# Cross-attention, mixture of experts and six local-attention transformer layers

A Trainium2 kernel in raw Bass, and a series of changes to it. Each change is traced through the code, then its result is given.

The kernel records instructions for the tensor, scalar, vector, pool and sync engines into five `Queue` objects and plays each one on its engine at the end. Sixteen tiles of 128 tokens pass through two of the three calls of `run` (the call between them takes the experts), where every stage carries a lag, so different tiles are in different stages within one step. The first run computes a cross-attention block and the routing, whose rows are scattered to DRAM, worked on by sixteen experts and gathered back; the second run computes another cross-attention block and six layers of attention and feed-forward. Work buffers in SBUF and PSUM come from `Ring` objects, whose `take` hands over the marks of the last use. Order between instructions comes from `Mark` values on semaphores, which the queues wait for.

## The inputs

The reference program's inputs, by name, type and shape:

~~~text
x: float32 [32, 64, 128]
ctx_768: float32 [32, 64, 96]
L0_xattn_Wq: float32 [128, 1024]
L0_xattn_Wk: float32 [96, 1024]
L0_xattn_Wv: float32 [96, 1024]
L0_xattn_Wo: float32 [1024, 128]
L0_xattn_bo: float32 [128]
L0_ffn_Wg: float32 [128, 16]
L0_ffn_bg: float32 [16]
L0_ffn_W1: float32 [16, 128, 512]
L0_ffn_b1: float32 [16, 512]
L0_ffn_W2: float32 [16, 512, 128]
L0_ffn_b2: float32 [16, 128]
L1_xattn_Wq: float32 [128, 128]
L1_xattn_Wk: float32 [128, 96]
L1_xattn_Wv: float32 [128, 96]
L1_xattn_Wo: float32 [128, 128]
L1_xattn_bo: float32 [128]
L1_ffn_Wqkv: float32 [6, 128, 3072]
L1_ffn_q_scale: float32 [6, 64]
L1_ffn_k_scale: float32 [6, 64]
L1_ffn_Wo: float32 [6, 1024, 128]
L1_ffn_ln_g: float32 [6, 128]
L1_ffn_ln_b: float32 [6, 128]
L1_ffn_W1: float32 [6, 128, 682]
L1_ffn_b1: float32 [6, 682]
L1_ffn_W2: float32 [6, 341, 128]
L1_ffn_b2: float32 [6, 128]
~~~

## The kernel

This version passes the check below. Parts that the changes do not touch are left out, as marked.

~~~python
from contextlib import ExitStack
import numpy as np
import concourse.bass as bass
from concourse import mybir
F32 = mybir.dt.float32
BF16 = mybir.dt.bfloat16
I32 = mybir.dt.int32
ALU = mybir.AluOpType
ACT = mybir.ActivationFunctionType
AX_X = mybir.AxisListType.X
P = 128
D = 128
BATCH, SEQ = 32, 64
TILES = BATCH * SEQ // P
CTX_D = 96
HEADS, HEAD_D = 16, 64
INNER = HEADS * HEAD_D
PAIRS = HEADS // 2
XHEADS, XHEAD_D = 4, 32
EXPERTS, HIDDEN = 16, 512
CAP = BATCH * SEQ // EXPERTS
SLOTS = EXPERTS * CAP
DEPTH = 6
WINDOW = 32
FF = D * 4 * 2 // 3
FF_CHUNKS = 3
GROUP = 4
LN_EPS = 1e-5
NORM_FLOOR = 1e-24
LN_SHIFT = 17
MASKED = -1e30
C_IDENT, C_SHIFT, C_TRI, C_ONES, C_MASK = 0, 128, 256, 384, 512
C_ROPE, C_EXPERT, C_END = 1024, 1280, 1296
B_MOE1, B_FF1, B_LNG, B_LNB, B_END = 0, 64, 100, 106, 112
R_BO0, R_BG, R_BO1, R_FF2, R_END = 0, 128, 144, 272, 1040
class Mark:
    def __init__(self, sem, value):
        self.sem, self.value = sem, value
class Queue:
    def __init__(self, counts):
        self.steps, self.waited, self.counts = [], {}, counts
    def wait(self, *marks):
        for m in marks:
            if isinstance(m, (list, tuple)):
                self.wait(*m)
            elif m is not None and self.waited.get(m.sem, 0) < m.value:
                self.waited[m.sem] = m.value
                self.steps.append((None, m.sem, m.value))
    def do(self, instruction, sem=None, by=1):
        self.steps.append((instruction, sem, by))
        if sem is None:
            return None
        self.counts[sem] = self.counts.get(sem, 0) + by
        return Mark(sem, self.counts[sem])
    def play(self, engine, sems):
        for instruction, sem, value in self.steps:
            if instruction is None:
                engine.wait_ge(sems[sem], value)
            elif sem is None:
                instruction(engine)
            else:
                instruction(engine).then_inc(sems[sem], value)
class Ring:
    def __init__(self, buffers):
        self.buffers, self.free, self.turn = buffers, [[] for _ in buffers], -1
    def take(self):
        self.turn = (self.turn + 1) % len(self.buffers)
        free, self.free[self.turn] = self.free[self.turn], None
        assert free is not None, "a buffer is taken before its last use is written down"
        return self.turn, self.buffers[self.turn], free
    def done(self, n, *marks):
        self.free[n] = list(marks)
def build(nc, t, out):
    counts = {}
    pe, act, dve, pool, sp = (Queue(counts) for _ in range(5))
    ctx = ExitStack()
    with ctx:
        def sb(name, shape, dt=F32):
            return ctx.enter_context(nc.sbuf_tensor(name, shape, dt))
        x = sb("x", [P, TILES, D])
        x_in = sb("x_in", [P, TILES, D])
        ctx_t = sb("ctx_t", [CTX_D, BATCH * SEQ])
        const = sb("const", [P, C_END])
        cols = sb("cols", [P, B_END])
        rows = sb("rows", [1, R_END])
        scales = sb("scales", [P, 2, DEPTH, HEAD_D])
        rope = sb("rope", [P, DEPTH, 4, HEAD_D])
        mask_b = sb("mask_b", [P, 512], BF16)
        ident_b = sb("ident_b", [P, P], BF16)
        tri_b = sb("tri_b", [P, P], BF16)
        ones_b = sb("ones_b", [P, P], BF16)
        w_in = [sb(f"w_in{n}", [P, 3 * INNER]) for n in range(2)]
        w_out = [sb(f"w_out{n}", [P, PAIRS, D]) for n in range(2)]
        w_ff1 = [sb(f"w_ff1{n}", [P, 2 * FF_CHUNKS, P]) for n in range(2)]
        w_ff2 = [sb(f"w_ff2{n}", [P, FF_CHUNKS, D]) for n in range(2)]
        wx = sb("wx", [P, 4, D])
        wg = sb("wg", [D, EXPERTS])
        def ring(name, n, shape, dt=F32):
            return Ring([sb(f"{name}{i}", shape, dt) for i in range(n)])
        r_stat = ring("stat", 8, [P, 12])
        r_xn = ring("xn", 4, [P, D])
# ... lines 102 to 116 left out
        r_gate = ring("gate", 2, [P, GROUP * P])
        r_hid = ring("hid", 1, [P, FF_CHUNKS, GROUP * P])
        r_big = Ring([ctx.enter_context(nc.psum_tensor(f"big{i}", [P, 1024], F32)) for i in range(3)])
        r_small = Ring([ctx.enter_context(nc.psum_tensor(f"small{i}", [P, 512], F32)) for i in range(2)])
        ident = const[:, C_IDENT:C_IDENT + P]
        shift = const[:, C_SHIFT:C_SHIFT + P]
        ones_row = const[0:1, C_ONES:C_ONES + P]
        m_const = sp.do(lambda e: e.dma_start(const[:, :], t["const"]), "const_loaded", 16)
        x_loaded = []
        x_d = t["x"].rearrange("(t p) d -> p t d", p=P)
        for q in range(4):
            a, b = 4 * q, 4 * q + 4
            x_loaded += 4 * [sp.do(lambda e, a=a, b=b: e.dma_start(x[:, a:b, :], x_d[:, a:b, :]),
                                   f"x_loaded{q}", 16)]
        for n, name in enumerate(("wq", "wk", "wv")):
            k = D if n == 0 else CTX_D
            m_wa = sp.do(lambda e, n=n, k=k, name=name: e.dma_start(
                w_in[1][0:k, n * INNER:(n + 1) * INNER], t[name]), "first_weights", 16)
        m_wa = sp.do(lambda e: e.dma_start(
            w_out[1][:, :, :], t["wo"].rearrange("(j p) n -> p j n", p=P)), "first_weights", 16)
        m_ctx = sp.do(lambda e: e.dma_start(ctx_t[:, :], t["ctx_t"]), "context_loaded", 16)
        for dst, src in ((cols[:, :], t["cols"]), (rows[:, :], t["rows"]), (wx[:, :, :], t["wx"]),
                         (wg[:, :], t["wg"]), (scales[:, :, :, :], t["scales"].to_broadcast([P, 2, DEPTH, HEAD_D]))):
            m_param = sp.do(lambda e, dst=dst, src=src: e.dma_start(dst, src), "parameters_loaded", 16)
        layer_free = [[], []]
        layer_loaded = {}
        def load_layer(n):
            b = n % 2
            sp.wait(layer_free[b])
            sem = f"layer_weights{b}"
            sp.do(lambda e: e.dma_start(w_in[b][:, :], t["wqkv"][n]), sem, 16)
            sp.do(lambda e: e.dma_start(w_out[b][:, :, :], t["lwo"][n].rearrange("(j p) n -> p j n", p=P)), sem, 16)
            sp.do(lambda e: e.dma_start(w_ff1[b][:, :, :], t["ff1"][n]), sem, 16)
            layer_loaded[n] = sp.do(lambda e: e.dma_start(
                w_ff2[b][:, :, :], t["ff2"][n].rearrange("(c p) n -> p c n", p=P)), sem, 16)
        load_layer(0)
        dve.wait(m_const)
        for dst, at, n in ((mask_b, C_MASK, 512), (ident_b, C_IDENT, P), (tri_b, C_TRI, P), (ones_b, C_ONES, P)):
            m_bf = dve.do(lambda e, dst=dst, at=at, n=n: e.tensor_copy(dst[:, :], const[:, at:at + n]), "bf16_constants")
        pool.wait(m_const, m_param)
        for n in range(DEPTH):
            for s in range(2):
                base = const[:, C_ROPE + 2 * s * HEAD_D:C_ROPE + 2 * (s + 1) * HEAD_D]
                m_rope = pool.do(lambda e, n=n, s=s, base=base: e.tensor_tensor(
                    rope[:, n, 2 * s, :], base[:, 0:HEAD_D], scales[:, s, n, :], ALU.mult), "rope_tables")
                half = HEAD_D // 2
                for h in range(2):
                    m_rope = pool.do(lambda e, n=n, s=s, base=base, h=h: e.tensor_tensor(
                        rope[:, n, 2 * s + 1, h * half:(h + 1) * half],
                        base[:, HEAD_D + h * half:HEAD_D + (h + 1) * half],
# ... lines 167 to 170 left out
        exp_tables()
        def norm_factors(src, mark):
            sn, st, sfree = r_stat.take()
            dve.wait(mark, sfree)
            m = dve.do(lambda e: e.bn_stats(st[:, 0:6], src), "norm_stats")
            dve.wait(m)
            m = dve.do(lambda e: e.bn_aggr(st[:, 6:8], st[:, 0:6]), "norm_stats")
            act.wait(m)
            m = act.do(lambda e: e.activation(st[:, 8:9], st[:, 7:8], ACT.Ln, bias=st[:, 9:10]), "log")
            act.wait(m)
            m = act.do(lambda e: e.activation(st[:, 8:9], st[:, 8:9], ACT.Exp, scale=-0.5), "inverse_root")
            return sn, st, m
        def layer_norm(src, factors, place=None):
            sn, st, m = factors
            n, xn, free = r_xn.take() if place is None else (None, None, None)
            dve.wait(m, free)
            dst = xn[:, :] if place is None else place
            m = dve.do(lambda e: e.tensor_scalar(dst, src, st[:, 6:7], st[:, 8:9], ALU.subtract, ALU.mult),
                       "normalized")
            r_stat.done(sn, m)
            return n, xn, m
# ... lines 192 to 197 left out
        def transposed(src, mark):
            ps_n, ps, ps_free = r_small.take()
            pe.wait(mark, ps_free, m_const)
            m_read = pe.do(lambda e: e.transpose(ps[:, 0:P], src, ident), "tile_turned")
            n, xt, free = r_xt.take()
            act.wait(m_read, free)
            m = act.do(lambda e: e.activation(xt[:, :], ps[:, 0:P], ACT.Copy), "tile_copied")
            r_small.done(ps_n, m)
            return n, xt, m, m_read
        def evacuate(ps_n, ps, width, ring_to, mark, sem):
            n, dst, free = ring_to.take()
            flat = dst[:, :] if len(dst.shape) == 2 else dst[:, :, :].rearrange("p a b -> p (a b)")
            act.wait(mark, free)
            m = act.do(lambda e: e.activation(flat[:, 0:width], ps[:, 0:width], ACT.Copy), sem)
            r_big.done(ps_n, m)
            return n, dst, m
        def input_factors(s):
            i = s["tile"]
            s["factors"] = norm_factors(x[:, i, :], x_ready[i])
        def input_turn(s):
            n, xn, m = layer_norm(x[:, s["tile"], :], s["factors"])
            s["xt_n"], s["xt"], s["xt_m"], m_read = transposed(xn[:, :], m)
            r_xn.done(n, m_read)
        def input_layer(s):
            i = s["tile"]
            ps_n, ps, ps_free = r_small.take()
            pe.wait(x_ready[i], ps_free)
            pe.do(lambda e: e.matmul(ps[0:64, 0:P], x[:, i, 0:64], ident, start=True, stop=True))
            m = pe.do(lambda e: e.matmul(ps[64:128, 0:P], x[:, i, 64:128], shift, start=True, stop=True),
# ... lines 227 to 233 left out
        def project_cross(s, which):
            i, first = s["tile"], s["kind"] == "A"
            n_out = PAIRS if first else 1
            ps_n, ps, free = r_big.take()
            pe.wait(free, s["xt_m"], m_ctx, m_wa if first else m_param)
            if which == "q":
                rhs, k = s["xt"][:, :], D
# ... lines 241 to 251 left out
        def project_cross_v(s):
            i, first = s["tile"], s["kind"] == "A"
            ps_n, ps, free = r_big.take()
            pe.wait(free, m_ctx, m_wa if first else m_param)
            lhs = ctx_t[:, i * P:(i + 1) * P]
            if first:
# ... lines 258 to 264 left out
        def project_layer(s, which):
            b, col = s["layer"] % 2, {"q": 0, "k": 1, "v": 2}[which]
            ps_n, ps, free = r_big.take()
            pe.wait(free, s["xt_m"], layer_loaded[s["layer"]])
            for c in range(2):
                at = col * INNER + c * 512
# ... lines 271 to 278 left out
        def rotate(s, which):
# ... lines 280 to 290 left out
            m_sin = dve.do(lambda e: e.tensor_tensor(halves(sn[:, :]), halves(raw[:, :])[:, :, ::-1, :], sine, ALU.mult),
                           "rotated")
            pool.wait(m_sin)
            m_add = pool.do(lambda e: e.tensor_tensor(cs[:, :], cs[:, :], sn[:, :], ALU.add), "rotation_added")
            r_sin.done(s_n, m_add)
            s[which + "_raw"] = (raw_n, raw, raw_m, m_sin)
            s[which + "_rows"] = [c_n, cs, m_add]
        def square(s, which):
            raw_n, raw, raw_m, m_sin = s[which + "_raw"]
            sq_n, sq, sq_free = r_sq.take()
            act.wait(raw_m, sq_free)
            m = act.do(lambda e: e.activation(sq[:, :], raw[:, :], ACT.Square), "squared")
            r_raw.done(raw_n, m_sin, m)
            s[which + "_sq"] = (sq_n, sq, m)
        def sum_squares(s, which):
            sq_n, sq, m_sq = s[which + "_sq"]
            col = "qk".index(which)
            if col == 0:
                s["norm"] = r_norm.take()
            nm, n_free = s["norm"][1:]
            dve.wait(n_free, m_sq)
            s["norm_m"] = dve.do(lambda e: e.tensor_reduce(
                nm[:, 0, col, :], sq[:, :].rearrange("p (h d) -> p h d", d=HEAD_D), AX_X, ALU.add), "norm_summed")
            r_sq.done(sq_n, s["norm_m"])
        def inverse_norms(s):
            nm, m = s["norm"][1], s["norm_m"]
            dve.wait(m)
            m = dve.do(lambda e: e.tensor_scalar(nm[:, 0, :, :], nm[:, 0, :, :], NORM_FLOOR, None, ALU.max),
                       "norm_summed")
            act.wait(m)
            m = act.do(lambda e: e.activation(nm[:, 1, :, :], nm[:, 0, :, :], ACT.Ln, scale=2.0 ** LN_SHIFT), "log")
            act.wait(m)
            s["norm_m"] = act.do(lambda e: e.activation(nm[:, 2, :, :], nm[:, 1, :, :], ACT.Exp,
                                                        bias=floor_shift[:, :], scale=-0.5), "inverse_root")
        def scale_rows(s, which):
            c_n, cs, m_add = s[which + "_rows"]
            n_n, nm, _ = s["norm"]
            col = "qk".index(which)
            heads = lambda ap: ap.rearrange("p (h d) -> p h d", d=HEAD_D)
            pool.wait(m_add, s["norm_m"])
            m = pool.do(lambda e: e.tensor_tensor(
                heads(cs[:, :]), heads(cs[:, :]),
                nm[:, 2, col, :, None].to_broadcast([P, HEADS, HEAD_D]), ALU.mult), "rows_ready")
            if col == 1:
                r_norm.done(n_n, m)
            s[which + "_rows"][2] = m
        def turn(s, which):
            c_n, cs, m_rows = s[which + "_rows"]
            ps_n, ps, free = r_big.take()
            pe.wait(free, m_rows)
            for j in range(PAIRS):
                m = pe.do(lambda e, j=j: e.transpose(ps[:, j * P:(j + 1) * P], cs[:, j * P:(j + 1) * P], ident),
                          "rows_turned" if j == PAIRS - 1 else None)
            r_cos.done(c_n, m)
            s[which + "_n"], s[which], s[which + "_m"] = evacuate(
                ps_n, ps, INNER, wide_rings[which], m, which + "_ready")
# ... lines 347 to 392 left out
        def exponentials(s):
            p_n, p, t_n, sm, m, width, groups, scale = s["soft"]
            act.wait(m)
            s["exp_m"] = act.do(lambda e: e.activation(p[:, 0:width], p[:, 0:width], ACT.Exp, scale=scale),
                                "exponentials")
        def normalize(s):
# ... lines 399 to 403 left out
            m = dve.do(lambda e: e.reciprocal(sm[:, 2 * HEADS:2 * HEADS + groups], sm[:, HEADS:HEADS + groups]),
                       "row_sum")
            pool.wait(m)
            m = pool.do(lambda e: e.tensor_tensor(
                grouped(p), grouped(p), sm[:, 2 * HEADS:2 * HEADS + groups, None].to_broadcast([P, groups, SEQ]),
# ... lines 409 to 411 left out
        def turn_probabilities(s):
            p_n, p, width = s["soft"][0], s["soft"][1], s["soft"][5]
            rings = rings_of[s["kind"]]
            ps_n, ps, free = r_big.take()
            pe.wait(free, s["p_m"])
            for j in range(width // P):
                m = pe.do(lambda e, j=j: e.transpose(ps[:, j * P:(j + 1) * P], p[:, j * P:(j + 1) * P], ident),
                          "probabilities_turned" if j == width // P - 1 else None)
            rings["p"].done(p_n, m)
            s["pt_n"], s["pt"], s["pt_m"] = evacuate(ps_n, ps, width, rings["pt"], m, "pt_ready")
        def weigh(s):
            wide = s["kind"] != "X"
            pairs, hd = (PAIRS, HEAD_D) if wide else (XHEADS // 2, XHEAD_D)
# ... lines 425 to 450 left out
        def output(s):
            i, kind = s["tile"], s["kind"]
            o = s["o"]
            ps_n, ps, free = r_small.take()
            pe.wait(free, s["o_m"], m_const, m_param)
            if kind != "L":
                at = R_BO0 if kind == "A" else R_BO1
                pe.do(lambda e: e.matmul(ps[:, 0:D], ones_row, rows[:, at:at + D], start=True, stop=False))
            n_in = 1 if kind == "X" else PAIRS
            for j in range(n_in):
                w = {"A": lambda j: w_out[1][:, j, :], "X": lambda j: wx[:, 3, :],
                     "L": lambda j: w_out[s["layer"] % 2][:, j, :]}[kind](j)
                m = pe.do(lambda e, j=j, w=w: e.matmul(ps[:, 0:D], o[:, j, :], w, start=(j == 0 and kind == "L"),
                                                       stop=(j == n_in - 1)), "output_projected" if j == n_in - 1 else None)
            rings_of[kind]["ot"].done(s["o_n"], m)
            dve.wait(m, x_read[i], x_ready[i])
            x_ready[i] = dve.do(lambda e: e.tensor_tensor(x[:, i, :], x[:, i, :], ps[:, 0:D], ALU.add), "x_updated")
            r_small.done(ps_n, x_ready[i])
            if kind == "X":
                pool.wait(x_ready[i])
                m_kept = pool.do(lambda e: e.tensor_copy(x_in[:, i, :], x[:, i, :]), "x_kept")
                dve.wait(m_kept)
                x_ready[i] = layer_norm(x[:, i, :], norm_factors(x[:, i, :], x_ready[i]), place=x[:, i, :])[2]
            s["done"] = m
        def ff_input(s):
            i = s["tile"]
            ps_n, ps, free = r_small.take()
            pe.wait(x_ready[i], free)
            m = pe.do(lambda e: e.matmul(ps[:, 0:64], shift, x[:, i, 64:128], start=True, stop=True), "shifted")
            x_read[i] = [m]
            n, xs, xs_free = r_xs.take()
            dve.wait(m, xs_free)
            m1 = dve.do(lambda e: e.tensor_copy(xs[:, 64:128], ps[:, 0:64]), "shifted_rows")
            m2 = dve.do(lambda e: e.tensor_copy(xs[:, 0:64], x[:, i, 0:64]), "shifted_rows")
            r_small.done(ps_n, m1)
            s["xs"] = (n, xs, norm_factors(xs[:, :], m2))
        def ff_norm(s):
            n, xs, factors = s["xs"]
            xn_n, xn, m = layer_norm(xs[:, :], factors)
            r_xs.done(n, m)
            s["xn"] = (xn_n, xn, m)
        def ff_turn(s):
            xn_n, xn, m = s["xn"]
            layer, g, k = s["layer"], s["group"], s["tile"] % GROUP
            ps_n, ps, free = r_small.take()
            pe.wait(m, free)
            m = pe.do(lambda e: e.transpose(ps[:, 0:P], xn[:, :], ident), "tile_turned")
            r_xn.done(xn_n, m)
            if k == 0:
                g["fx_n"], g["fx"], g["fx_free"] = r_ffx.take()
            act.wait(m, g["fx_free"], m_param)
            fx = g["fx"]
            g["fx_m"] = act.do(lambda e: e.activation(
                fx[:, k * P:(k + 1) * P], ps[:, 0:P], ACT.Identity, bias=cols[:, B_LNB + layer:B_LNB + layer + 1],
                scale=cols[:, B_LNG + layer:B_LNG + layer + 1]), "tile_copied")
            r_small.done(ps_n, g["fx_m"])
        def ff_hidden(s):
            if s["tile"] % GROUP != GROUP - 1:
                return
            layer, g = s["layer"], s["group"]
            b = layer % 2
            g["h_n"], hid, h_free = r_hid.take()
            g["h"] = hid
            for c in range(FF_CHUNKS):
                ps_n, ps, free = r_big.take()
                pe.wait(free, g["fx_m"], layer_loaded[layer])
                pe.do(lambda e, c=c, ps=ps: e.matmul(ps[:, 0:512], w_ff1[b][:, FF_CHUNKS + c, :], g["fx"][:, :],
                                                     start=True, stop=True))
                m = pe.do(lambda e, c=c, ps=ps: e.matmul(ps[:, 512:1024], w_ff1[b][:, c, :], g["fx"][:, :],
                                                         start=True, stop=True), "hidden_projected")
                at = B_FF1 + 2 * FF_CHUNKS * layer + c
                g_n, gate, g_free = r_gate.take()
                act.wait(m, g_free)
                m_g = act.do(lambda e, ps=ps, at=at, gate=gate: e.activation(
                    gate[:, :], ps[:, 0:512], ACT.Gelu,
                    bias=cols[:, at + FF_CHUNKS:at + FF_CHUNKS + 1]), "gated")
                dve.wait(m_g, h_free)
                g["h_m"] = dve.do(lambda e, ps=ps, at=at, gate=gate, c=c: e.scalar_tensor_tensor(
                    out=hid[:, c, :], in0=ps[:, 512:1024], scalar=cols[:, at:at + 1], in1=gate[:, :],
                    op0=ALU.add, op1=ALU.mult), "hidden_ready")
                r_gate.done(g_n, g["h_m"])
                r_big.done(ps_n, g["h_m"])
            exp_tables()
            r_ffx.done(g["fx_n"], m)
        def ff_output(s):
            layer, i, g = s["layer"], s["tile"], s["group"]
            k, hid = i % GROUP, g["h"]
            ps_n, ps, free = r_small.take()
            pe.wait(free, g["h_m"])
            at = R_FF2 + layer * D
            pe.do(lambda e: e.matmul(ps[:, 0:D], ones_row, rows[:, at:at + D], start=True, stop=False))
            for c in range(FF_CHUNKS):
                m = pe.do(lambda e, c=c: e.matmul(ps[:, 0:D], hid[:, c, k * P:(k + 1) * P], w_ff2[layer % 2][:, c, :],
                                                  start=False, stop=(c == FF_CHUNKS - 1)),
                          "ff_projected" if c == FF_CHUNKS - 1 else None)
            dve.wait(m, x_read[i])
            x_ready[i] = dve.do(lambda e: e.tensor_tensor(x[:, i, :], x[:, i, :], ps[:, 0:D], ALU.add), "x_updated")
            r_small.done(ps_n, x_ready[i])
            if k == GROUP - 1:
                r_hid.done(g["h_n"], m)
            if i == TILES - 1 and layer + 2 < DEPTH:
                layer_free[layer % 2] = [m]
                load_layer(layer + 2)
            if layer == DEPTH - 1:
                pool.wait(x_ready[i])
                m = pool.do(lambda e: e.tensor_tensor(x_in[:, i, :], x_in[:, i, :], x[:, i, :], ALU.add),
                            "result_ready")
                sp.wait(m)
                s["stored"] = sp.do(lambda e: e.dma_start(out[i * P:(i + 1) * P, :], x_in[:, i, :]), "stored", 16)
        r_xs = ring("xs", 2, [P, D])
        logits = sb("logits", [P, TILES, EXPERTS])
        work = ring("route_work", 2, [P, EXPERTS])
        onehot_b = sb("onehot_b", [P, TILES, EXPERTS], BF16)
        chosen_b = sb("chosen_b", [P, TILES, EXPERTS], BF16)
        top = sb("top", [P, 8, TILES])
        slot = sb("slot", [P, 2, TILES], I32)
        r_b2 = ring("moe_b2", 4, [1, D])
        zeros_n, zeros_buf, _ = r_hid.take()
        zeros = zeros_buf[:, 0:2, :].rearrange("p a b -> p (a b)")
        dispatched = t["dispatched"]
        answers = t["answers"]
        m_z = pool.do(lambda e: e.memset(zeros, 0.0), "zeros")
        sp.wait(m_z)
        d_v = dispatched.rearrange("(h p s) d -> h p (s d)", h=2, p=P)
        for h in range(2):
# ... lines 576 to 579 left out
        def load_expert(e_id):
            n1, both, free1 = r_cos.take()
            n2, b2, free2 = r_b2.take()
            w1, w2 = both[:, 0:HIDDEN], both[:, HIDDEN:].rearrange("p (c d) -> p c d", d=D)
            sp.wait(free1, free2)
            sem = f"expert_weights{n1}"
            sp.do(lambda e: e.dma_start(w1, t["mw1"][e_id]), sem, 16)
            sp.do(lambda e: e.dma_start(b2[:, :], t["mb2"][e_id:e_id + 1, :]), sem, 16)
            m = sp.do(lambda e: e.dma_start(w2, t["mw2"][e_id].rearrange("(c p) d -> p c d", p=P)), sem, 16)
            expert_w[e_id] = (n1, w1, w2, n2, b2, m)
        for e_id in range(4):
            load_expert(e_id)
        def route_factors(s):
            i = s["tile"]
            s["factors"] = norm_factors(x[:, i, :], x_ready[i])
        def route_turn(s):
            i = s["tile"]
            s["kept"] = layer_norm(x[:, i, :], s["factors"], place=x_in[:, i, :])[2]
            s["rt_n"], s["rt"], s["rt_m"], _ = transposed(x_in[:, i, :], s["kept"])
        def route_logits(s):
            i = s["tile"]
            ps_n, ps, free = r_small.take()
            pe.wait(s["rt_m"], free, m_param)
            pe.do(lambda e: e.matmul(ps[:, 0:EXPERTS], s["rt"][:, :], wg[:, :], start=True, stop=False))
            m = pe.do(lambda e: e.matmul(ps[:, 0:EXPERTS], ones_row, rows[:, R_BG:R_BG + EXPERTS],
                                         start=False, stop=True), "logits_ready")
            r_xt.done(s["rt_n"], m)
            dve.wait(m)
            s["logits"] = dve.do(lambda e: e.tensor_copy(logits[:, i, :], ps[:, 0:EXPERTS]), "logits_copied")
            r_small.done(ps_n, s["logits"])
        def chain(fn, *marks):
            dve.wait(*marks)
            m = dve.do(fn, "routing")
            dve.wait(m)
            return m
        def route_choice(s):
# ... lines 616 to 628 left out
            work.done(w_n, m)
        def route_count(s):
            i = s["tile"]
            s["count_n"], ps, free = r_small.take()
            s["count"] = ps
            pe.wait(s["choice"], free, m_bf)
            pe.do(lambda e: e.matmul(ps[:, 0:EXPERTS], tri_b[:, :], onehot_b[:, i, :], start=True, stop=False))
            s["count_m"] = pe.do(lambda e: e.matmul(ps[:, 0:EXPERTS], ones_b[:, :], chosen_b[:, i, :],
                                                    start=False, stop=True), "earlier_counted")
        def route_slot(s):
            i = s["tile"]
            ps = s["count"]
# ... lines 641 to 648 left out
            chain(lambda e: e.tensor_scalar(top[:, 6, i:i + 1], top[:, 4, i:i + 1], float(CAP), float(2 * SLOTS),
                                            ALU.is_ge, ALU.mult))
            chain(lambda e: e.tensor_tensor(top[:, 5, i:i + 1], top[:, 5, i:i + 1], top[:, 6, i:i + 1], ALU.add))
            m = chain(lambda e: e.tensor_copy(slot[:, 0, i:i + 1], top[:, 5, i:i + 1]))
            pool.wait(m, m_clear, s["kept"])
            s["dispatched"] = pool.do(lambda e: e.indirect_dma_start(
                out=dispatched, out_offset=bass.IndirectOffsetOnAxis(ap=slot[:, 0, i:i + 1], axis=0),
                in_=x_in[:, i, :], in_offset=None, bounds_check=SLOTS - 1, oob_is_err=False), "dispatched", 16)
            chain(lambda e: e.tensor_scalar(top[:, 7, i:i + 1], top[:, 5, i:i + 1], float(SLOTS), None, ALU.min))
            s["slot"] = chain(lambda e: e.tensor_copy(slot[:, 1, i:i + 1], top[:, 7, i:i + 1]))
        m_chosen = dve.do(lambda e: e.memset(chosen_b[:, 0, :], 0.0), "epsilon")
        dve.wait(m_chosen)
        def gates(tiles):
            whole = [P, TILES, EXPERTS]
            m = chain(lambda e: e.tensor_tensor(logits[:, :, :], logits[:, :, :],
                                                top[:, 0, :, None].to_broadcast(whole), ALU.subtract))
            act.wait(m)
            m = act.do(lambda e: e.activation(logits[:, :, :], logits[:, :, :], ACT.Exp), "gate_exponentials")
            chain(lambda e: e.tensor_reduce(top[:, 1, :], logits[:, :, :], AX_X, ALU.add), m)
            chain(lambda e: e.reciprocal(top[:, 2, :], top[:, 1, :]))
        QUARTER = EXPERTS // 4
        tokens, replies = [], []
        by_expert = lambda ap: ap.rearrange("(e p) d -> p e d", p=P)
        def load_tokens(tiles):
            sp.wait(tiles[-1]["dispatched"])
            for h in range(2):
                tokens.append(r_raw.take())
                replies.append(r_sin.take())
                for q in range(2):
                    first = (2 * h + q) * QUARTER
                    sp.wait(tokens[h][2])
                    m = sp.do(lambda e, h=h, q=q, first=first: e.dma_start(
                        tokens[h][1][:, q * QUARTER * D:(q + 1) * QUARTER * D].rearrange("p (e d) -> p e d", d=D),
                        by_expert(dispatched[first * CAP:(first + QUARTER) * CAP, :])), f"tokens_loaded{2 * h + q}", 16)
                    for s in experts[first:first + QUARTER]:
                        s["tokens_m"] = m
        def expert_turn(s):
            h, k = divmod(s["expert"], EXPERTS // 2)
            n, buf, _ = tokens[h]
            s["xt_n"], s["xt"], s["xt_m"], m = transposed(buf[:, k * D:(k + 1) * D], s["tokens_m"])
            if k == EXPERTS // 2 - 1:
                r_raw.done(n, m)
        def expert_hidden(s):
# ... lines 692 to 694 left out
            for c in range(HIDDEN // P):
                m = pe.do(lambda e, c=c: e.matmul(
                    ps[:, c * P:(c + 1) * P], w1[:, c * P:(c + 1) * P], xt[:, :], start=True, stop=True),
                    "expert_hidden" if c == HIDDEN // P - 1 else None)
            r_xt.done(s["xt_n"], m)
            s["h_n"], hb, h_free = r_sq.take()
            s["h"] = hb
            act.wait(m, h_free, m_param)
            for c in range(HIDDEN // P):
                at = B_MOE1 + s["expert"] * (HIDDEN // P) + c
# ... lines 705 to 738 left out
        answered = []
        def fetch_answers(tiles):
            pool.wait(tiles[-1]["dispatched"], tiles[-1]["slot"], answered[-1], m_zero_row)
            for s in tiles:
                i = s["tile"]
                s["back"] = pool.do(lambda e, i=i: e.indirect_dma_start(
                    out=x_in[:, i, :], out_offset=None, in_=answers,
                    in_offset=bass.IndirectOffsetOnAxis(ap=slot[:, 1, i:i + 1], axis=0),
                    bounds_check=SLOTS, oob_is_err=False), f"answer_fetched{i}", 16)
        def add_answer(s):
            i = s["tile"]
            dve.wait(s["back"])
            x_ready[i] = dve.do(lambda e: e.scalar_tensor_tensor(
                out=x[:, i, :], in0=x_in[:, i, :], scalar=top[:, 2, i:i + 1], in1=x[:, i, :],
                op0=ALU.mult, op1=ALU.add), "x_updated")
        def run(stages):
            for step in range(max(len(items) + lag for _, items, lag in stages)):
                for stage, items, lag in stages:
                    if 0 <= step - lag < len(items):
                        stage(items[step - lag])
        project = lambda which: lambda s: (project_layer if s["kind"] == "L" else project_cross)(s, which)
        turn_of = lambda which: lambda s: turn(s, which)
        first = [{"kind": "A", "tile": i} for i in range(TILES)]
        run([
            (scores, first, 2),
            (route_logits, first, 5),
            (turn_probabilities, first, 3),
            (project("k"), first, 1),
            (route_choice, first, 5),
            (exponentials, first, 2),
            (input_factors, first, 0),
            (weigh, first, 3),
            (project("q"), first, 1),
            (normalize, first, 2),
            (route_factors, first, 4),
            (project_cross_v, first, 1),
            (route_count, first, 5),
            (output, first, 3),
            (route_slot, first, 5),
            (input_turn, first, 0),
            (route_turn, first, 4),
        ])
        layer_free[1] = [first[-1]["done"]]
        experts = [{"expert": n} for n in range(EXPERTS)]
        load_tokens(first)
        gates(first)
        run([
            (expert_turn, experts, 0),
            (expert_hidden, experts, 1),
            (expert_output, experts, 2),
        ])
        fetch_answers(first)
        load_layer(1)
        second = [{"kind": "X", "tile": i, "back": first[i]["back"]} for i in range(TILES)]
        groups = [[{} for _ in range(TILES // GROUP)] for _ in range(DEPTH)]
        layers = [{"kind": "L", "layer": n, "tile": i, "group": groups[n][i // GROUP]}
                  for n in range(DEPTH) for i in range(TILES)]
        start = 6
        of = lambda stage, which: lambda s: stage(s, which)
        run([
            (scores, layers, start + 2),
            (turn_probabilities, layers, start + 3),
            (add_answer, second, 0),
            (input_factors, second, 0),
            (scores, second, 3),
            (project("q"), layers, start),
            (ff_input, layers, start + 4),
            (exponentials, layers, start + 2),
            (exponentials, second, 3),
            (of(rotate, "q"), layers, start),
            (turn_probabilities, second, 4),
            (project("k"), layers, start),
            (normalize, layers, start + 2),
            (normalize, second, 3),
            (of(rotate, "k"), layers, start),
            (ff_norm, layers, start + 4),
            (of(square, "q"), layers, start),
            (weigh, layers, start + 3),
            (ff_hidden, layers, start + 5),
            (input_turn, second, 1),
            (project("k"), second, 2),
            (project_cross_v, second, 2),
            (project("q"), second, 2),
            (project("v"), layers, start),
            (of(square, "k"), layers, start),
            (of(sum_squares, "q"), layers, start),
            (ff_output, layers, start + 8),
            (turn_of("q"), layers, start + 1),
            (turn_of("k"), layers, start + 1),
            (weigh, second, 4),
            (of(sum_squares, "k"), layers, start),
            (inverse_norms, layers, start),
            (of(scale_rows, "q"), layers, start),
            (of(scale_rows, "k"), layers, start),
            (ff_turn, layers, start + 4),
            (output, layers, start + 3),
            (output, second, 4),
            (input_layer, layers, start - 1),
        ])
        sp.wait(layers[-1]["stored"])
        sems = {name: ctx.enter_context(nc.semaphore(name)) for name in counts}
        block = ctx.enter_context(nc.Block())
        @block.sync
        def _(e):
            sp.play(e, sems)
        @block.scalar
        def _(e):
            act.play(e, sems)
        @block.gpsimd
        def _(e):
            pool.play(e, sems)
        @block.vector
        def _(e):
            dve.play(e, sems)
        @block.tensor
        def _(e):
            pe.play(e, sems)
def shape_constants():
    f = np.float32
    c = np.zeros((P, C_END), f)
    tok = np.arange(P)
    c[:, C_IDENT:C_IDENT + P] = np.eye(P)
    c[:, C_SHIFT:C_SHIFT + P] = (tok[:, None] + 1 == tok[None, :]) & (tok[None, :] % SEQ != 0)
# ... lines 862 to 868 left out
    freqs = (pos[:, None] * inv_freq[None, :]).astype(f)
    base = ((half + f(0.4 * HEAD_D)) / f(1.4 * HEAD_D)).astype(f)
    power = ((pos - f(SEQ // 2)) / f(WINDOW // 2)).astype(f)
    scale = (base[None, :] ** power[:, None]).astype(f)
    cos, sin = np.cos(freqs).astype(f), np.sin(freqs).astype(f)
    for s, sc in enumerate((scale, f(1.0) / scale)):
        block = np.concatenate([cos * sc, cos * sc, -sin * sc, sin * sc], 1)
        c[:, C_ROPE + 2 * s * HEAD_D:C_ROPE + 2 * (s + 1) * HEAD_D] = np.tile(block, (2, 1))
    c[:, C_EXPERT:C_EXPERT + EXPERTS] = np.arange(EXPERTS)
    return c
def kernel(**inputs):
    import concourse.bacc as bacc
    from concourse.bass_utils import run_bass_kernel_spmd
    v = {k: np.ascontiguousarray(a) for k, a in inputs.items()}
    chunks = 2 * FF_CHUNKS
    ff1 = np.zeros((DEPTH, D, 2, FF_CHUNKS * P), np.float32)
    ff1[:, :, :, :FF] = v["L1_ffn_W1"].reshape(DEPTH, D, 2, FF)
    ffb = np.zeros((DEPTH, 2, FF_CHUNKS * P), np.float32)
    ffb[:, :, :FF] = v["L1_ffn_b1"].reshape(DEPTH, 2, FF)
    ff2 = np.zeros((DEPTH, FF_CHUNKS * P, D), np.float32)
    ff2[:, :FF] = v["L1_ffn_W2"]
    cols = np.concatenate([
        v["L0_ffn_b1"].reshape(EXPERTS * HIDDEN // P, P).T,
        ffb.reshape(DEPTH * chunks, P).T, v["L1_ffn_ln_g"].T, v["L1_ffn_ln_b"].T], 1)
    rows = np.concatenate([v["L0_xattn_bo"], v["L0_ffn_bg"], v["L1_xattn_bo"],
                           v["L1_ffn_b2"].reshape(-1)])[None]
    wx = np.zeros((P, 4, D), np.float32)
    for n, name in enumerate(("Wq", "Wk", "Wv", "Wo")):
        w = v["L1_xattn_" + name].T
        wx[:w.shape[0], n] = w
    arrays = {
        "const": shape_constants(),
        "x": v["x"].reshape(-1, D),
        "ctx_t": np.ascontiguousarray(v["ctx_768"].reshape(-1, CTX_D).T),
        "wq": v["L0_xattn_Wq"], "wk": v["L0_xattn_Wk"], "wv": v["L0_xattn_Wv"], "wo": v["L0_xattn_Wo"],
        "cols": np.ascontiguousarray(cols), "rows": np.ascontiguousarray(rows), "wx": wx,
        "wg": v["L0_ffn_Wg"],
        "scales": np.stack([v["L1_ffn_q_scale"], v["L1_ffn_k_scale"]])[None],
        "wqkv": v["L1_ffn_Wqkv"], "lwo": v["L1_ffn_Wo"],
        "ff1": ff1.reshape(DEPTH, D, chunks, P), "ff2": ff2,
        "mw1": v["L0_ffn_W1"], "mw2": v["L0_ffn_W2"], "mb2": v["L0_ffn_b2"],
    }
    nc = bacc.Bacc("TRN2", target_bir_lowering=False, num_devices=1)
    t = {name: nc.dram_tensor(name + "_dram", a.shape, mybir.dt.from_np(a.dtype), kind="ExternalInput").ap()
         for name, a in arrays.items()}
    t["dispatched"] = nc.dram_tensor("dispatched", [SLOTS, D], F32, kind="Internal").ap()
    t["answers"] = nc.dram_tensor("answers", [SLOTS + 1, D], F32, kind="Internal").ap()
    out = nc.dram_tensor("out_dram", [BATCH * SEQ, D], F32, kind="ExternalOutput").ap()
    build(nc, t, out)
    r = run_bass_kernel_spmd(nc, [{name + "_dram": a for name, a in arrays.items()}], core_ids=[0])
    return r.results[0]["out_dram"].reshape(BATCH, SEQ, D)
~~~

## The check

Each version is built for the chip and then run in the instruction-level simulator with its race detector on. The run must end, and the outputs must be finite and agree with the reference within bounds. A version can fail by a data race (a PSUM bank conflict among them), a semaphore race, a deadlock, NaN or inf, wrong values, a read of memory that it has not written, or a refusal by the build. The simulator fills memory that was never written with NaN and refuses most reads of bytes that still belong to an earlier tile.

## Change 1, to the kernel above

~~~diff
--- before.py
+++ after.py
@@ -670,7 +670,7 @@
         tokens, replies = [], []
         by_expert = lambda ap: ap.rearrange("(e p) d -> p e d", p=P)
         def load_tokens(tiles):
-            sp.wait(tiles[-1]["dispatched"])
+            sp.wait([s["dispatched"] for s in tiles])
             for h in range(2):
                 tokens.append(r_raw.take())
                 replies.append(r_sin.take())
~~~

The change makes `load_tokens` have the sync queue wait on the `"dispatched"` mark of every tile in turn, where it waited on the last tile's mark alone. Two things are to be checked: whether each value of the semaphore `dispatched` that the sync queue now waits for is one that the scatters in flight reach in a determined way, and whether all sixteen scatters have landed before `dispatched` is read.

`Queue.wait` walks a list mark by mark and records each value above the one already waited for. Every scatter in `route_slot` adds 16 to the one semaphore `dispatched`, so the sixteen marks stand at 16, 32 and so on to 256, and the sync queue receives sixteen waits. The scatters leave the pool queue behind `pool.wait(m, m_clear, s["kept"])`. That line names neither an earlier scatter's mark nor anything the sync queue issues after these waits, so the second tile's scatter may be in flight with the first. The Trainium skill's DMA page states that the 16 is posted by engines finishing independently, and that two DMAs in flight on one semaphore fill each other's count. The wait for 16 therefore has no determined producer, which is a semaphore race on `dispatched`.

The last wait is for 256, which is 16 scatters times 16, so all of them have landed before `dispatched` is read. On a chip the smaller waits would do no harm for that reason; the check's race detector still refuses them.

Verdict: it fails with a semaphore race.

Result: the version failed with a semaphore race.

~~~text
SemaphoreRace: Pool (I-5109) increments semaphore 146:dispatched from 16 to 32 and is not ordered after SP (I-95)'s wait for it >= 16, which can be met by Pool (I-5102) (incremented it to 16) and also by this update: on hardware the wait may pass after either.
~~~

## Change 2, to the kernel above

~~~diff
--- before.py
+++ after.py
@@ -467,11 +467,14 @@
             x_ready[i] = dve.do(lambda e: e.tensor_tensor(x[:, i, :], x[:, i, :], ps[:, 0:D], ALU.add), "x_updated")
             r_small.done(ps_n, x_ready[i])
             if kind == "X":
-                pool.wait(x_ready[i])
-                m_kept = pool.do(lambda e: e.tensor_copy(x_in[:, i, :], x[:, i, :]), "x_kept")
-                dve.wait(m_kept)
-                x_ready[i] = layer_norm(x[:, i, :], norm_factors(x[:, i, :], x_ready[i]), place=x[:, i, :])[2]
+                dve.wait(x_ready[i])
+                s["kept"] = dve.do(lambda e: e.tensor_copy(x_in[:, i, :], x[:, i, :]), "x_kept")
+                s["factors"] = norm_factors(x[:, i, :], x_ready[i])
             s["done"] = m
+        def enter_layers(s):
+            i = s["tile"]
+            dve.wait(s["kept"])
+            x_ready[i] = layer_norm(x[:, i, :], s["factors"], place=x[:, i, :])[2]
         def ff_input(s):
             i = s["tile"]
             ps_n, ps, free = r_small.take()
@@ -772,11 +775,11 @@
             (normalize, first, 2),
             (route_factors, first, 4),
             (project_cross_v, first, 1),
-            (route_count, first, 5),
-            (output, first, 3),
-            (route_slot, first, 5),
             (input_turn, first, 0),
             (route_turn, first, 4),
+            (route_count, first, 5),
+            (route_slot, first, 5),
+            (output, first, 3),
         ])
         layer_free[1] = [first[-1]["done"]]
         experts = [{"expert": n} for n in range(EXPERTS)]
@@ -815,24 +818,25 @@
             (of(square, "q"), layers, start),
             (weigh, layers, start + 3),
             (ff_hidden, layers, start + 5),
-            (input_turn, second, 1),
+            (weigh, second, 4),
             (project("k"), second, 2),
             (project_cross_v, second, 2),
             (project("q"), second, 2),
             (project("v"), layers, start),
+            (output, second, 4),
             (of(square, "k"), layers, start),
             (of(sum_squares, "q"), layers, start),
             (ff_output, layers, start + 8),
             (turn_of("q"), layers, start + 1),
             (turn_of("k"), layers, start + 1),
-            (weigh, second, 4),
             (of(sum_squares, "k"), layers, start),
             (inverse_norms, layers, start),
             (of(scale_rows, "q"), layers, start),
             (of(scale_rows, "k"), layers, start),
+            (enter_layers, second, 4),
             (ff_turn, layers, start + 4),
             (output, layers, start + 3),
-            (output, second, 4),
+            (input_turn, second, 1),
             (input_layer, layers, start - 1),
         ])
         sp.wait(layers[-1]["stored"])
@@ -904,6 +908,7 @@
         "cols": np.ascontiguousarray(cols), "rows": np.ascontiguousarray(rows), "wx": wx,
         "wg": v["L0_ffn_Wg"],
         "scales": np.stack([v["L1_ffn_q_scale"], v["L1_ffn_k_scale"]])[None],
+        "ff_bias": v["L1_ffn_b2"][None],
         "wqkv": v["L1_ffn_Wqkv"], "lwo": v["L1_ffn_Wo"],
         "ff1": ff1.reshape(DEPTH, D, chunks, P), "ff2": ff2,
         "mw1": v["L0_ffn_W1"], "mw2": v["L0_ffn_W2"], "mb2": v["L0_ffn_b2"],
~~~

The change copies `x` to `x_in` on the vector queue, splits the following normalization into a stage `enter_layers`, reorders stages in both runs and adds an input array `ff_bias`. Two things are to be checked: whether the overwrite of `x[:, i, :]` in `enter_layers` follows every read of the old rows and precedes `input_layer`, and whether `r_stat`, `r_small` and `r_xt` buffers are released before being retaken.

In `output` the vector queue adds into `x[:, i, :]`, waits for that mark, copies the rows to `x_in` as `s["kept"]`, and `norm_factors` issues `bn_stats` on them. `enter_layers` waits for `s["kept"]`, and `layer_norm` waits for the `"inverse_root"` mark, which the scalar queue reaches only after `bn_aggr` and hence `bn_stats`. Both reads end before the in-place `tensor_scalar`. That is step i + 4; `input_layer` follows in step i + 5 with `pe.wait(x_ready[i], ps_free)` on the new mark.

`r_stat` has 8 buffers. Its longest hold, `input_factors` to `input_turn` one step later, spans at most five takes: two each by `ff_input` and `output`, one by `input_factors`. In `r_small`, `route_count` and `route_slot` are now adjacent, with no take between. For `r_xt`, the first run keeps its takers and readers in order, and in the second `input_turn` now follows the preceding tile's projections. Every wait names a mark recorded earlier in build order, so no circle forms. The array `ff_bias` is an unread input.

Verdict: it passes the check.

Result: the version passed the check.

## Change 3, on top of change 2

~~~diff
--- before.py
+++ after.py
@@ -32,7 +32,7 @@
 C_IDENT, C_SHIFT, C_TRI, C_ONES, C_MASK = 0, 128, 256, 384, 512
 C_ROPE, C_EXPERT, C_END = 1024, 1280, 1296
 B_MOE1, B_FF1, B_LNG, B_LNB, B_END = 0, 64, 100, 106, 112
-R_BO0, R_BG, R_BO1, R_FF2, R_END = 0, 128, 144, 272, 1040
+R_BO0, R_BG, R_BO1, R_END = 0, 128, 144, 272
 class Mark:
     def __init__(self, sem, value):
         self.sem, self.value = sem, value
@@ -85,6 +85,7 @@
         rows = sb("rows", [1, R_END])
         scales = sb("scales", [P, 2, DEPTH, HEAD_D])
         rope = sb("rope", [P, DEPTH, 4, HEAD_D])
+        ff_bias = sb("ff_bias", [P, DEPTH, D])
         mask_b = sb("mask_b", [P, 512], BF16)
         ident_b = sb("ident_b", [P, P], BF16)
         tri_b = sb("tri_b", [P, P], BF16)
@@ -136,7 +137,8 @@
             w_out[1][:, :, :], t["wo"].rearrange("(j p) n -> p j n", p=P)), "first_weights", 16)
         m_ctx = sp.do(lambda e: e.dma_start(ctx_t[:, :], t["ctx_t"]), "context_loaded", 16)
         for dst, src in ((cols[:, :], t["cols"]), (rows[:, :], t["rows"]), (wx[:, :, :], t["wx"]),
-                         (wg[:, :], t["wg"]), (scales[:, :, :, :], t["scales"].to_broadcast([P, 2, DEPTH, HEAD_D]))):
+                         (wg[:, :], t["wg"]), (scales[:, :, :, :], t["scales"].to_broadcast([P, 2, DEPTH, HEAD_D])),
+                         (ff_bias[:, :, :], t["ff_bias"].to_broadcast([P, DEPTH, D]))):
             m_param = sp.do(lambda e, dst=dst, src=src: e.dma_start(dst, src), "parameters_loaded", 16)
         layer_free = [[], []]
         layer_loaded = {}
@@ -486,6 +488,9 @@
             m1 = dve.do(lambda e: e.tensor_copy(xs[:, 64:128], ps[:, 0:64]), "shifted_rows")
             m2 = dve.do(lambda e: e.tensor_copy(xs[:, 0:64], x[:, i, 0:64]), "shifted_rows")
             r_small.done(ps_n, m1)
+            pool.wait(m2, x_read[i], m_param)
+            s["biased"] = pool.do(lambda e: e.tensor_tensor(
+                x[:, i, :], x[:, i, :], ff_bias[:, s["layer"], :], ALU.add), "bias_added")
             s["xs"] = (n, xs, norm_factors(xs[:, :], m2))
         def ff_norm(s):
             n, xs, factors = s["xs"]
@@ -540,13 +545,11 @@
             k, hid = i % GROUP, g["h"]
             ps_n, ps, free = r_small.take()
             pe.wait(free, g["h_m"])
-            at = R_FF2 + layer * D
-            pe.do(lambda e: e.matmul(ps[:, 0:D], ones_row, rows[:, at:at + D], start=True, stop=False))
             for c in range(FF_CHUNKS):
                 m = pe.do(lambda e, c=c: e.matmul(ps[:, 0:D], hid[:, c, k * P:(k + 1) * P], w_ff2[layer % 2][:, c, :],
-                                                  start=False, stop=(c == FF_CHUNKS - 1)),
+                                                  start=(c == 0), stop=(c == FF_CHUNKS - 1)),
                           "ff_projected" if c == FF_CHUNKS - 1 else None)
-            dve.wait(m, x_read[i])
+            dve.wait(m, s["biased"])
             x_ready[i] = dve.do(lambda e: e.tensor_tensor(x[:, i, :], x[:, i, :], ps[:, 0:D], ALU.add), "x_updated")
             r_small.done(ps_n, x_ready[i])
             if k == GROUP - 1:
@@ -835,8 +838,8 @@
             (of(scale_rows, "k"), layers, start),
             (enter_layers, second, 4),
             (ff_turn, layers, start + 4),
+            (input_turn, second, 1),
             (output, layers, start + 3),
-            (input_turn, second, 1),
             (input_layer, layers, start - 1),
         ])
         sp.wait(layers[-1]["stored"])
@@ -894,8 +897,7 @@
     cols = np.concatenate([
         v["L0_ffn_b1"].reshape(EXPERTS * HIDDEN // P, P).T,
         ffb.reshape(DEPTH * chunks, P).T, v["L1_ffn_ln_g"].T, v["L1_ffn_ln_b"].T], 1)
-    rows = np.concatenate([v["L0_xattn_bo"], v["L0_ffn_bg"], v["L1_xattn_bo"],
-                           v["L1_ffn_b2"].reshape(-1)])[None]
+    rows = np.concatenate([v["L0_xattn_bo"], v["L0_ffn_bg"], v["L1_xattn_bo"]])[None]
     wx = np.zeros((P, 4, D), np.float32)
     for n, name in enumerate(("Wq", "Wk", "Wv", "Wo")):
         w = v["L1_xattn_" + name].T
~~~

The change loads `ff_bias` across all partitions, adds it to `x` on the pool queue in `ff_input`, drops the bias matmul from `ff_output` and moves `input_turn`. Two things are to be checked: whether the pool add on `x[:, i, :]` is ordered against every other access to those rows, and whether the matmul with `start=(c == 0)` begins each accumulation in `ps` afresh.

`pool.wait(m2, x_read[i], m_param)` covers the stage's two readers of `x[:, i, :]`: the shift matmul in `x_read[i] = [m]` and the vector copy `m2`. That matmul had waited for `x_ready[i]`, the last write. `m_param` now stands at 6 × 16 = 96, all six loads, so `ff_bias` is complete. The next write, in `ff_output` four steps later, waits for `s["biased"]`, and the next layer's `input_layer` waits for the `x_ready[i]` made there. `xs` was filled before the add, so the bias enters the residual sum once only.

`FF_CHUNKS` is 3: the matmul for `c` = 0 starts, the other two add. A `small` buffer is 512 fp32, 2 KiB, and the output covers 128 partitions; the Trainium skill's PSUM page has a starting matmul clear the bits of its bank over the quadrants written, and overwrite.

`rows` shrinks to 128 + 16 + 128 = 272, giving up the 768 values `ff_bias` takes per partition. `input_turn` and `output` each release their `r_small` buffer inside the stage, so the swap holds none.

Verdict: it passes the check.

Result: the version passed the check.

## Change 4, on top of change 3

~~~diff
--- before.py
+++ after.py
@@ -137,8 +137,7 @@
             w_out[1][:, :, :], t["wo"].rearrange("(j p) n -> p j n", p=P)), "first_weights", 16)
         m_ctx = sp.do(lambda e: e.dma_start(ctx_t[:, :], t["ctx_t"]), "context_loaded", 16)
         for dst, src in ((cols[:, :], t["cols"]), (rows[:, :], t["rows"]), (wx[:, :, :], t["wx"]),
-                         (wg[:, :], t["wg"]), (scales[:, :, :, :], t["scales"].to_broadcast([P, 2, DEPTH, HEAD_D])),
-                         (ff_bias[:, :, :], t["ff_bias"].to_broadcast([P, DEPTH, D]))):
+                         (wg[:, :], t["wg"]), (scales[:, :, :, :], t["scales"].to_broadcast([P, 2, DEPTH, HEAD_D]))):
             m_param = sp.do(lambda e, dst=dst, src=src: e.dma_start(dst, src), "parameters_loaded", 16)
         layer_free = [[], []]
         layer_loaded = {}
@@ -838,8 +837,8 @@
             (of(scale_rows, "k"), layers, start),
             (enter_layers, second, 4),
             (ff_turn, layers, start + 4),
+            (output, layers, start + 3),
             (input_turn, second, 1),
-            (output, layers, start + 3),
             (input_layer, layers, start - 1),
         ])
         sp.wait(layers[-1]["stored"])
~~~

The change takes the `ff_bias` entry out of the list of parameter loads and places `input_turn` after the layers' `output` stage. Two things are to be checked: whether every element of `ff_bias` that the pool add in `ff_input` reads has been written by then, and whether the order of takes from `r_small` and `r_xn` lets every queue proceed with `input_turn` in its new place.

The SBUF tensor `ff_bias` has three lines in the version it starts from: `ff_bias = sb("ff_bias", [P, DEPTH, D])`, its entry in the parameter list, and the pool add in `ff_input`. The first only reserves space. The second was the write, a DMA of 6 × 128 fp32 to each partition, and it is removed. The loop now issues five DMAs, to `cols`, `rows`, `wx`, `wg` and `scales`, and `m_param` stands at 5 × 16 = 80. The pool queue's wait for `m_param` is thus met by loads that leave `ff_bias` untouched. In step 10 of the second run `ff_input` for layer 0, tile 0 reads `ff_bias[:, 0, :]`, which has never been written; a chip would add leftover bytes to `x`.

The move of `input_turn` is harmless. It and the layers' `output` each take and release their `r_small` buffer inside the stage, `input_turn` does the same with `r_xn`, and their waits name marks already recorded. The kernel breaks at the first read of `ff_bias`.

Verdict: it reads memory that it has not written, or goes out of bounds.

Result: the version read memory that it had not written, or went out of bounds.

~~~text
RuntimeError: Attempt to read data for sbuf tensor ff_bias (id: 14) accessed memory that's uninitialized
~~~

## Change 5, on top of change 2

~~~diff
--- before.py
+++ after.py
@@ -835,8 +835,8 @@
             (of(scale_rows, "k"), layers, start),
             (enter_layers, second, 4),
             (ff_turn, layers, start + 4),
+            (input_turn, second, 1),
             (output, layers, start + 3),
-            (input_turn, second, 1),
             (input_layer, layers, start - 1),
         ])
         sp.wait(layers[-1]["stored"])
@@ -908,7 +908,6 @@
         "cols": np.ascontiguousarray(cols), "rows": np.ascontiguousarray(rows), "wx": wx,
         "wg": v["L0_ffn_Wg"],
         "scales": np.stack([v["L1_ffn_q_scale"], v["L1_ffn_k_scale"]])[None],
-        "ff_bias": v["L1_ffn_b2"][None],
         "wqkv": v["L1_ffn_Wqkv"], "lwo": v["L1_ffn_Wo"],
         "ff1": ff1.reshape(DEPTH, D, chunks, P), "ff2": ff2,
         "mw1": v["L0_ffn_W1"], "mw2": v["L0_ffn_W2"], "mb2": v["L0_ffn_b2"],
~~~

The change places `input_turn` before the layers' `output` stage in the second run and drops `ff_bias` from the arrays passed to the kernel. Two things are to be checked: whether the new order of takes from `r_small` leaves the tensor, scalar and vector queues without a circular wait, and whether nothing in `build` refers to `t["ff_bias"]`.

At the end of a step `r_small`, with 2 buffers, is now taken by `ff_turn`, `input_turn`, `output` and `input_layer` in that order. `ff_turn` releases its buffer with `g["fx_m"]`, `transposed` releases that of `input_turn` with its `"tile_copied"` mark, and `output` with `x_ready[i]`, each inside the stage. So `output` on the tensor queue waits for the scalar copy of `ff_turn`, and `input_layer` for that of `input_turn`, both recorded earlier. The vector `tensor_scalar` in `input_turn` waits for factors issued one step before. Since every wait names a mark already recorded, following waits always leads backwards in build order, and no circle can close. The two swapped stages also touch different rows: tile t − 1 against tile t − 9 of layer 0 in step t.

The version it starts from adds `"ff_bias"` to `arrays` and no use of it in `build`, and the kernel before that built with no such key in `t`. The bias still travels in `rows`, 272 + 6 × 128 = 1040 wide, and `ff_output` still reads it at `R_FF2 + layer * D`.

Verdict: it passes the check.

Result: the version passed the check.
